# Retimed transposes and copies of the next chunk's first six fields in the chunk tail of a raw-Bass DLRM tower kernel

A Trainium2 kernel in raw Bass, reviewed for correctness before it was run.

## The reference

~~~python
import numpy as np
import jax
import jax.numpy as jnp
def _softmax(x, axis=-1):
    return jax.nn.softmax(x, axis=axis)
def _gelu(x):
    return jax.nn.gelu(x, approximate=True)
def _silu(x):
    return jax.nn.silu(x)
def _sigmoid(x):
    return jax.nn.sigmoid(x)
def _layernorm(x, axis=-1, eps=1e-05):
    m = jnp.mean(x, axis=axis, keepdims=True)
    v = jnp.var(x, axis=axis, keepdims=True)
    return (x - m) / jnp.sqrt(v + eps)
def _scatter_add(tgt, idx, src, axis=0):
    return tgt.at[idx].add(src)
def _segment_sum(src, seg, n):
    return jax.ops.segment_sum(src, seg, n)
kernel_name = 'mk_dlrm_tower_d1_rec_r8_fd3d3f'
def setup_inputs(seed: int=0):
    np.random.seed(seed)
    _w = jnp.asarray
    def _rec_inputs():
        import jax
        import jax.numpy as jnp
        _tk = jax.random.key(seed)
        dense_ctx = jax.random.normal(jax.random.fold_in(_tk, 190), (2048, 16), jnp.float32)
        ids = jnp.stack([jax.random.randint(jax.random.fold_in(_tk, 200 + f), (2048,), 0, v, jnp.int32) for f, v in enumerate([1000, 1000, 1250, 12500, 1250, 125000, 125000, 12500, 12500, 1250, 1000, 1250, 1250, 1250, 12500, 125000, 1250, 1250, 1250, 1000, 1000, 12500, 12500, 1000, 12500, 1000, 1250, 1250, 1250, 1250, 1250, 1250])], axis=1)
        tbl_0 = 0.05 * jax.random.normal(jax.random.fold_in(_tk, 500 + 0), (1000, 64), jnp.float32)
        tbl_1 = 0.05 * jax.random.normal(jax.random.fold_in(_tk, 500 + 1), (1000, 64), jnp.float32)
        tbl_2 = 0.05 * jax.random.normal(jax.random.fold_in(_tk, 500 + 2), (1250, 64), jnp.float32)
        tbl_3 = 0.05 * jax.random.normal(jax.random.fold_in(_tk, 500 + 3), (12500, 64), jnp.float32)
        tbl_4 = 0.05 * jax.random.normal(jax.random.fold_in(_tk, 500 + 4), (1250, 64), jnp.float32)
        tbl_5 = 0.05 * jax.random.normal(jax.random.fold_in(_tk, 500 + 5), (125000, 64), jnp.float32)
        tbl_6 = 0.05 * jax.random.normal(jax.random.fold_in(_tk, 500 + 6), (125000, 64), jnp.float32)
        tbl_7 = 0.05 * jax.random.normal(jax.random.fold_in(_tk, 500 + 7), (12500, 64), jnp.float32)
        tbl_8 = 0.05 * jax.random.normal(jax.random.fold_in(_tk, 500 + 8), (12500, 64), jnp.float32)
        tbl_9 = 0.05 * jax.random.normal(jax.random.fold_in(_tk, 500 + 9), (1250, 64), jnp.float32)
        tbl_10 = 0.05 * jax.random.normal(jax.random.fold_in(_tk, 500 + 10), (1000, 64), jnp.float32)
        tbl_11 = 0.05 * jax.random.normal(jax.random.fold_in(_tk, 500 + 11), (1250, 64), jnp.float32)
        tbl_12 = 0.05 * jax.random.normal(jax.random.fold_in(_tk, 500 + 12), (1250, 64), jnp.float32)
        tbl_13 = 0.05 * jax.random.normal(jax.random.fold_in(_tk, 500 + 13), (1250, 64), jnp.float32)
        tbl_14 = 0.05 * jax.random.normal(jax.random.fold_in(_tk, 500 + 14), (12500, 64), jnp.float32)
        tbl_15 = 0.05 * jax.random.normal(jax.random.fold_in(_tk, 500 + 15), (125000, 64), jnp.float32)
        tbl_16 = 0.05 * jax.random.normal(jax.random.fold_in(_tk, 500 + 16), (1250, 64), jnp.float32)
        tbl_17 = 0.05 * jax.random.normal(jax.random.fold_in(_tk, 500 + 17), (1250, 64), jnp.float32)
        tbl_18 = 0.05 * jax.random.normal(jax.random.fold_in(_tk, 500 + 18), (1250, 64), jnp.float32)
        tbl_19 = 0.05 * jax.random.normal(jax.random.fold_in(_tk, 500 + 19), (1000, 64), jnp.float32)
        tbl_20 = 0.05 * jax.random.normal(jax.random.fold_in(_tk, 500 + 20), (1000, 64), jnp.float32)
        tbl_21 = 0.05 * jax.random.normal(jax.random.fold_in(_tk, 500 + 21), (12500, 64), jnp.float32)
        tbl_22 = 0.05 * jax.random.normal(jax.random.fold_in(_tk, 500 + 22), (12500, 64), jnp.float32)
        tbl_23 = 0.05 * jax.random.normal(jax.random.fold_in(_tk, 500 + 23), (1000, 64), jnp.float32)
        tbl_24 = 0.05 * jax.random.normal(jax.random.fold_in(_tk, 500 + 24), (12500, 64), jnp.float32)
        tbl_25 = 0.05 * jax.random.normal(jax.random.fold_in(_tk, 500 + 25), (1000, 64), jnp.float32)
        tbl_26 = 0.05 * jax.random.normal(jax.random.fold_in(_tk, 500 + 26), (1250, 64), jnp.float32)
        tbl_27 = 0.05 * jax.random.normal(jax.random.fold_in(_tk, 500 + 27), (1250, 64), jnp.float32)
        tbl_28 = 0.05 * jax.random.normal(jax.random.fold_in(_tk, 500 + 28), (1250, 64), jnp.float32)
        tbl_29 = 0.05 * jax.random.normal(jax.random.fold_in(_tk, 500 + 29), (1250, 64), jnp.float32)
        tbl_30 = 0.05 * jax.random.normal(jax.random.fold_in(_tk, 500 + 30), (1250, 64), jnp.float32)
        tbl_31 = 0.05 * jax.random.normal(jax.random.fold_in(_tk, 500 + 31), (1250, 64), jnp.float32)
        _rk = jax.random.fold_in(_tk, 7)
        W_top1 = 0.0441942 * jax.random.normal(jax.random.fold_in(_tk, 801), (512, 512), jnp.float32)
        W_top2 = 0.0441942 * jax.random.normal(jax.random.fold_in(_tk, 802), (512, 256), jnp.float32)
        W_top3 = 0.0625 * jax.random.normal(jax.random.fold_in(_tk, 803), (256, 1), jnp.float32)
        b_top1 = jnp.zeros((512,), jnp.float32)
        b_top2 = jnp.zeros((256,), jnp.float32)
        return (dense_ctx, ids, tbl_0, tbl_1, tbl_2, tbl_3, tbl_4, tbl_5, tbl_6, tbl_7, tbl_8, tbl_9, tbl_10, tbl_11, tbl_12, tbl_13, tbl_14, tbl_15, tbl_16, tbl_17, tbl_18, tbl_19, tbl_20, tbl_21, tbl_22, tbl_23, tbl_24, tbl_25, tbl_26, tbl_27, tbl_28, tbl_29, tbl_30, tbl_31, W_top1, b_top1, W_top2, b_top2, W_top3)
    dense_ctx, ids, tbl_0, tbl_1, tbl_2, tbl_3, tbl_4, tbl_5, tbl_6, tbl_7, tbl_8, tbl_9, tbl_10, tbl_11, tbl_12, tbl_13, tbl_14, tbl_15, tbl_16, tbl_17, tbl_18, tbl_19, tbl_20, tbl_21, tbl_22, tbl_23, tbl_24, tbl_25, tbl_26, tbl_27, tbl_28, tbl_29, tbl_30, tbl_31, W_top1, b_top1, W_top2, b_top2, W_top3 = _rec_inputs()
    def _L0_rec_setup():
        import jax, jax.numpy as jnp
        import numpy as np
        B, F, E = (512, 32, 64)
        P = F * (F - 1) // 2
        key = jax.random.key(seed)
        k1, k2 = jax.random.split(key)
        x = jax.random.normal(k1, (B, F, E), dtype=jnp.float32)
        kernel = jax.random.normal(k2, (E, P, E), dtype=jnp.float32) * 0.05
        return {'x': x, 'kernel': kernel}
    _L0_rec_all = _L0_rec_setup()
    _L0_rec_in = {k: v for k, v in _L0_rec_all.items() if k in ('kernel',)}
    del _L0_rec_all
    return {'dense_ctx': dense_ctx, 'ids': ids, 'tbl_0': tbl_0, 'tbl_1': tbl_1, 'tbl_2': tbl_2, 'tbl_3': tbl_3, 'tbl_4': tbl_4, 'tbl_5': tbl_5, 'tbl_6': tbl_6, 'tbl_7': tbl_7, 'tbl_8': tbl_8, 'tbl_9': tbl_9, 'tbl_10': tbl_10, 'tbl_11': tbl_11, 'tbl_12': tbl_12, 'tbl_13': tbl_13, 'tbl_14': tbl_14, 'tbl_15': tbl_15, 'tbl_16': tbl_16, 'tbl_17': tbl_17, 'tbl_18': tbl_18, 'tbl_19': tbl_19, 'tbl_20': tbl_20, 'tbl_21': tbl_21, 'tbl_22': tbl_22, 'tbl_23': tbl_23, 'tbl_24': tbl_24, 'tbl_25': tbl_25, 'tbl_26': tbl_26, 'tbl_27': tbl_27, 'tbl_28': tbl_28, 'tbl_29': tbl_29, 'tbl_30': tbl_30, 'tbl_31': tbl_31, 'W_top1': W_top1, 'b_top1': b_top1, 'W_top2': W_top2, 'b_top2': b_top2, 'W_top3': W_top3, 'L0_rec_kernel': _L0_rec_in['kernel']}
def reference(dense_ctx, ids, tbl_0, tbl_1, tbl_2, tbl_3, tbl_4, tbl_5, tbl_6, tbl_7, tbl_8, tbl_9, tbl_10, tbl_11, tbl_12, tbl_13, tbl_14, tbl_15, tbl_16, tbl_17, tbl_18, tbl_19, tbl_20, tbl_21, tbl_22, tbl_23, tbl_24, tbl_25, tbl_26, tbl_27, tbl_28, tbl_29, tbl_30, tbl_31, W_top1, b_top1, W_top2, b_top2, W_top3, L0_rec_kernel):
    import jax
    import jax.numpy as jnp
    def _L0_rec_ref(x, kernel):
        import jax, jax.numpy as jnp
        import numpy as np
        B, F, E = (512, 32, 64)
        P = F * (F - 1) // 2
        nf = x.shape[1]
        row_idx, col_idx = np.triu_indices(nf, k=1)
        p = x[:, row_idx, :]
        q = x[:, col_idx, :]
        kp = jnp.einsum('bpe,fpe,bpf->bp', p, kernel, q)
        return kp
    e = jnp.stack([tbl_0[ids[:, 0]], tbl_1[ids[:, 1]], tbl_2[ids[:, 2]], tbl_3[ids[:, 3]], tbl_4[ids[:, 4]], tbl_5[ids[:, 5]], tbl_6[ids[:, 6]], tbl_7[ids[:, 7]], tbl_8[ids[:, 8]], tbl_9[ids[:, 9]], tbl_10[ids[:, 10]], tbl_11[ids[:, 11]], tbl_12[ids[:, 12]], tbl_13[ids[:, 13]], tbl_14[ids[:, 14]], tbl_15[ids[:, 15]], tbl_16[ids[:, 16]], tbl_17[ids[:, 17]], tbl_18[ids[:, 18]], tbl_19[ids[:, 19]], tbl_20[ids[:, 20]], tbl_21[ids[:, 21]], tbl_22[ids[:, 22]], tbl_23[ids[:, 23]], tbl_24[ids[:, 24]], tbl_25[ids[:, 25]], tbl_26[ids[:, 26]], tbl_27[ids[:, 27]], tbl_28[ids[:, 28]], tbl_29[ids[:, 29]], tbl_30[ids[:, 30]], tbl_31[ids[:, 31]]], axis=1)
    z = _L0_rec_ref(e, L0_rec_kernel)
    z = z.reshape(z.shape[0], -1)
    h = jnp.concatenate([z, dense_ctx], axis=1)
    h = jnp.maximum(h @ W_top1 + b_top1, 0.0)
    h = jnp.maximum(h @ W_top2 + b_top2, 0.0)
    y = h @ W_top3
    return y
_drawn_inputs = setup_inputs
def setup_inputs(seed=0):
    import zlib
    import numpy as np
    out = dict(_drawn_inputs(seed))
    spreads = {'b_top1': (0.0, 0.1), 'b_top2': (0.0, 0.1)}
    factors = {'tbl_0': 6.411,
     'tbl_1': 6.147,
     'tbl_2': 5.83,
     'tbl_3': 5.56,
     'tbl_4': 4.783,
     'tbl_5': 6.163,
     'tbl_6': 5.811,
     'tbl_7': 4.851,
     'tbl_8': 5.701,
     'tbl_9': 5.501,
     'tbl_10': 5.629,
     'tbl_11': 5.298,
     'tbl_12': 5.386,
     'tbl_13': 5.036,
     'tbl_14': 5.854,
     'tbl_15': 5.466,
     'tbl_16': 5.235,
     'tbl_17': 5.766,
     'tbl_18': 5.137,
     'tbl_19': 5.536,
     'tbl_20': 5.433,
     'tbl_21': 5.701,
     'tbl_22': 5.942,
     'tbl_23': 5.769,
     'tbl_24': 5.762,
     'tbl_25': 5.344,
     'tbl_26': 5.616,
     'tbl_27': 5.485,
     'tbl_28': 6.007,
     'tbl_29': 5.548,
     'tbl_30': 5.655,
     'tbl_31': 6.104}
    for name, (base, spread) in spreads.items():
        noise = np.random.default_rng([zlib.crc32(name.encode()), seed]).standard_normal(out[name].shape)
        drawn = base * np.exp(spread * noise) if base else spread * noise
        out[name] = jnp.asarray(drawn.astype(out[name].dtype))
    for name, factor in factors.items():
        out[name] = (out[name] * factor).astype(out[name].dtype)
    return out
~~~

## The kernel before

This version passed the check below.

~~~python
from contextlib import ExitStack
import concourse.bass as bass
from concourse import mybir
F32 = mybir.dt.float32
F32R = mybir.dt.float32r
I32 = mybir.dt.int32
ALU = mybir.AluOpType
ACT = mybir.ActivationFunctionType
P = 128
BATCH, FIELDS, E = 2048, 32, 64
PAIRS = FIELDS * (FIELDS - 1) // 2
DENSE, H1, H2 = 16, 512, 256
CHUNK = 512
CHUNKS = BATCH // CHUNK
SUBS = CHUNK // P
GROUPS = FIELDS // 2
ROW_SLOTS = 8
TWICE_SLOTS = 2
SPLIT_SLOTS = 5
PROD_SLOTS = 4
RAW_UNDER = 9
STAGE_SLOTS = GROUPS - 1 - RAW_UNDER
AHEAD = 6
FIRST_AHEAD = 5
DOUBLED_AHEAD = 2
EARLY_AT = {6: 0, 7: 1, 8: 3, 9: 4, 10: 6, 11: 8}
GATHERED_AT = {5: 1, 6: 1, 7: 3, 8: 3, 9: 6, 10: 7, 11: 10, 12: 11, 13: 14, 14: 17, 15: 20}
NEXT_AT = [3, 5, 8, 10, 12, 14]
WARM = {0: 24, 1: 7, 2: 12, 3: 12, 4: 12, 6: 9, 7: 3, 8: 9, 10: 3}
DELAY = 1
FIRST_STAGES = [6, 11, 15, 19, 24, 28]
FIELD_STAGES = {5: 4, 6: 3, 7: 4, 8: 3, 9: 3, 10: 3, 11: 3}
UNIT_STAGES = 0.5
KT = H1 // P
OT = H1 // P
HT = H2 // P
SEL_ROWS = 32
LAST_ROWS = SEL_ROWS - DENSE // 4
def plan_units():
    units = []
    for g in range(1, GROUPS):
        if g % 2:
            units.append(("diag", g // 2))
        units += [("full", a, g) for a in range(g)]
    return units
UNITS = plan_units()
NU = len(UNITS)
UNIT_COLS = [3 * E if u[0] == "diag" else 4 * E for u in UNITS]
COL_OF = [sum(UNIT_COLS[:n]) for n in range(NU)]
KW_COLS = sum(UNIT_COLS)
STAGE_COLS = 8 * E
STAGES = -(-KW_COLS // STAGE_COLS)
UNIT_AT = {u: n for n, u in enumerate(UNITS)}
GROUP_OF = [2 * u[1] + 1 if u[0] == "diag" else u[2] for u in UNITS]
def sum_plan():
    return [(n, x) for n, u in enumerate(UNITS) for x in range(1 if u[0] == "diag" else 2)]
SUMS = sum_plan()
PER_TILE = 4 * SEL_ROWS // 2
def pairs_of(n, x):
    u = UNITS[n]
    if u[0] == "diag":
        return [(4 * u[1], 4 * u[1] + 1), (4 * u[1] + 2, 4 * u[1] + 3)]
    return [(2 * u[1], 2 * u[2] + x), (2 * u[1] + 1, 2 * u[2] + x)]
def plan_slots():
    group_slots = {1: (2, 4), 2: (0, 3), 3: (1, 2), 4: (4, 0), 5: (3, 1), 6: (2, 4)}
    slots = [None, 1]
    for g in range(1, GROUPS):
        slots += group_slots.get(g, (0, 3) if g % 2 else (1, 2))
    return slots
SLOT_OF = plan_slots()
def last_unit_of(f):
    return UNIT_AT[("diag", f // 4)] if f % 4 == 1 else UNIT_AT[("full", f // 2 - 1, f // 2)]
def slot_free_after(f):
    for before in range(f - 1, max(0, f - FIELDS), -1):
        if SLOT_OF[before % FIELDS] == SLOT_OF[f % FIELDS]:
            return last_unit_of(before) if before < FIELDS else None
    return None
def plan_events(early, start, end):
    after = {}
    for f in range(start, end):
        before = f // 2 - 1
        if f in early:
            at = early[f]
        elif f >= FIELDS:
            at = UNIT_AT[("full", 0, GROUPS - 1)] + NEXT_AT[f - FIELDS]
        elif before > 6:
            at = UNIT_AT[("full", 0, before)] + (before // 2 if f % 2 else 1)
        else:
            at = GROUP_OF.index(before) + (2 if f % 2 else 0)
        after.setdefault(at, []).append(f)
    events = []
    for n in range(NU):
        events += [("unit", n)] + [("prep", f) for f in after.get(n, [])]
    return events
def plan_vector_events(events):
    at, unit = {}, 0
    for kind, n in events:
        if kind == "unit":
            unit = n
        else:
            at[n] = unit
    order = [e for e in events if e[0] == "unit"]
    for f in reversed(at):
        group_starts = GROUP_OF.index(f // 2) if f < FIELDS else NU
        late = max(at[f], min(at[f] + DELAY, group_starts - 2, at.get(f + 2, NU)))
        order.insert(order.index(("unit", late)) + 1, ("prep", f))
    return order
def plan_sums(events):
    at, issued = [], 0
    for kind, n in events:
        ready = sum(s[0] <= n - 2 for s in SUMS) if kind == "unit" else 0
        todo = []
        while ready - issued >= 4:
            todo += range(issued, issued + 4)
            issued += 4
        if kind == "unit" and issued < sum(s[0] <= n - PROD_SLOTS + 1 for s in SUMS):
            todo += range(issued, ready)
            issued = ready
        at.append(todo)
    return at, list(range(issued, len(SUMS)))
class Plan:
    def __init__(self, early, start, end):
        self.events = plan_events(early, start, end)
        self.vector_events = plan_vector_events(self.events)
        self.sums_at, self.sums_left = plan_sums(self.events)
FIRST = Plan(GATHERED_AT, FIRST_AHEAD, FIELDS + AHEAD)
MIDDLE = Plan(EARLY_AT, AHEAD, FIELDS + AHEAD)
LAST = Plan(EARLY_AT, AHEAD, FIELDS)
def stages_of(n):
    return -(-(COL_OF[n] + UNIT_COLS[n]) // STAGE_COLS)
def plan_stages():
    done, count = {}, FIRST_STAGES[-1]
    for kind, n in FIRST.events[:FIRST.events.index(("prep", 2 * RAW_UNDER))]:
        if kind == "prep":
            count += FIELD_STAGES.get(n, 0)
        elif n > GATHERED_AT[max(FIELD_STAGES)]:
            count += UNIT_STAGES
        done[kind, n] = min(STAGES, int(count))
    done[kind, n] = STAGES
    return done
STAGES_DONE = plan_stages()
Z_LOADS = 5
MLP_LOADS = 2 + 4 + (CHUNKS - 1) * Z_LOADS
def tower_kernel(nc, ids, dense_t, k_units, w1, b1, w2, b2, w3, tables, y_out):
    ctx = ExitStack()
    with ctx:
        def sb(name, shape, dt=F32):
            return ctx.enter_context(nc.sbuf_tensor(name, shape, dt))
        def ps(name, shape):
            return ctx.enter_context(nc.psum_tensor(name, shape, F32))
        def sem(name):
            return ctx.enter_context(nc.semaphore(name))
        kw_at = -(-nc.sbuf_base // 32) * 32
        kw = sb("kw", [P, KW_COLS], F32R)
        x_pair_at = -(-nc.sbuf_base // 32) * 32
        x_pair = sb("x_pair", [P, GROUPS - 1, CHUNK])
        z_out = sb("z_out", [P, CHUNK])
        x_high = sb("x_high", [P, SPLIT_SLOTS, CHUNK], F32R)
        x_low = sb("x_low", [P, SPLIT_SLOTS, CHUNK], F32R)
        prod = sb("prod", [P, PROD_SLOTS, 2, CHUNK])
        rows = sb("rows", [P, ROW_SLOTS, SUBS, E])
        rows_twice = sb("rows_twice", [P, TWICE_SLOTS, SUBS, 2, E])
        idx = sb("idx", [P, 2, FIELDS // 2 * SUBS], I32)
        ident = sb("ident", [P, P])
        sel = sb("sel", [P, 2 * SEL_ROWS])
        b1_sb = sb("b1_sb", [P, OT])
        b2_sb = sb("b2_sb", [P, HT])
        w3_sb = sb("w3_sb", [P, HT])
        k_raw = nc.alloc_sbuf_tensor_at("k_raw", [P, STAGE_SLOTS, STAGE_COLS], F32,
                                        offset=x_pair_at + RAW_UNDER * CHUNK * 4)
        taken = [kw_at]
        def over_kw(name, shape):
            t = nc.alloc_sbuf_tensor_at(name, shape, F32, offset=taken[0])
            n = 4
            for d in shape[1:]:
                n *= d
            taken[0] += n
            return t
        z_in = over_kw("z_in", [P, CHUNKS, KT, CHUNK])
        w1_sb = over_kw("w1_sb", [P, KT, H1])
        w2_sb = over_kw("w2_sb", [P, OT, H2])
        units_under_loads = sum(4 * col < taken[0] - kw_at for col in COL_OF)
        h1_sb = over_kw("h1_sb", [P, CHUNKS, OT, CHUNK])
        h2_sb = over_kw("h2_sb", [P, CHUNKS, HT, CHUNK])
        y_sb = over_kw("y_sb", [P, CHUNK])
        assert taken[0] - kw_at <= KW_COLS * 4
        z_dram = nc.dram_tensor("z_scratch", [CHUNKS, KT, P, CHUNK], F32, kind="Internal").ap()
        t_ps = [ps(f"t_ps{i}", [P, 2, CHUNK]) for i in range(2)]
        z_ps = [ps(f"z_ps{i}", [P, CHUNK]) for i in range(2)]
        xt_ps = [ps(f"xt_ps{i}", [P, CHUNK]) for i in range(2)]
        idx_landed = [sem(f"idx_landed{i}") for i in range(2)]
        rows_landed = [sem(f"rows_landed{i}") for i in range(ROW_SLOTS)]
        k_landed = [sem(f"k_landed{i}") for i in range(STAGE_SLOTS)]
        small_landed = sem("small_landed")
        zeros_set = sem("zeros_set")
        ident_set = sem("ident_set")
        sel_zeros_set = sem("sel_zeros_set")
        sel_set = sem("sel_set")
        field_turn = sem("field_turn")
        rows_doubled = sem("rows_doubled")
        xt_ready = sem("xt_ready")
        x_copied = sem("x_copied")
        x_ready = sem("x_ready")
        k_high = sem("k_high")
        k_ready = sem("k_ready")
        t_ready = sem("t_ready")
        prod_ready = sem("prod_ready")
        prod_used = sem("prod_used")
        z_copied = sem("z_copied")
        z_stored = sem("z_stored")
        mlp_landed = sem("mlp_landed")
        z_last_landed = sem("z_last_landed")
        h1_summed = sem("h1_summed")
        h1_ready = sem("h1_ready")
        h2_summed = sem("h2_summed")
        h2_ready = sem("h2_ready")
        y_summed = sem("y_summed")
        y_ready = sem("y_ready")
        y_stored = sem("y_stored")
        block = ctx.enter_context(nc.Block())
        @block.sync
        def _(sp):
            def load_idx(c, half):
                sp.dma_start(idx[:, half, :], ids[c, half]).then_inc(idx_landed[half], 16)
            for half in range(2):
                load_idx(0, half)
            for s in range(STAGES):
                slot = s % STAGE_SLOTS
                if s >= STAGE_SLOTS:
                    sp.wait_ge(k_ready, s - STAGE_SLOTS + 1)
                lo, hi = s * STAGE_COLS, min((s + 1) * STAGE_COLS, KW_COLS)
                sp.dma_start(k_raw[:, slot, 0:hi - lo], k_units[:, lo:hi]).then_inc(k_landed[slot], 16)
                if s == 4:
                    sp.dma_start(b1_sb[:, :], b1).then_inc(small_landed, 16)
                    sp.dma_start(b2_sb[:, :], b2).then_inc(small_landed, 16)
                    sp.dma_start(w3_sb[:, :], w3).then_inc(small_landed, 16)
            def store_z(c, k):
                sp.wait_ge(z_copied, c * KT + k + 1)
                sp.dma_start(z_dram[c, k], z_out[:, :]).then_inc(z_stored, 16)
            def next_idx(c, half):
                sp.wait_ge(rows_doubled, c * FIELDS + (half + 1) * (FIELDS // 2))
                load_idx(c + 1, half)
            def load_z(c, landed):
                sp.dma_start(z_in[:, c, 0:KT - 1, :], z_dram[c, 0:KT - 1].rearrange("k p b -> p k b")
                             ).then_inc(landed, 16)
                for q in range(4):
                    own = slice(SEL_ROWS * q, SEL_ROWS * q + LAST_ROWS)
                    sp.dma_start(z_in[own, c, KT - 1, :], z_dram[c, KT - 1, own, :]).then_inc(landed, 16)
            with sp.Fori(0, CHUNKS - 1) as c:
                store_z(c, 0)
                next_idx(c, 0)
                store_z(c, 1)
                store_z(c, 2)
                next_idx(c, 1)
                store_z(c, 3)
            store_z(CHUNKS - 1, 0)
            store_z(CHUNKS - 1, 1)
            sp.wait_ge(t_ready, (CHUNKS - 1) * NU + units_under_loads)
            sp.wait_ge(z_stored, (CHUNKS - 1) * KT * 16)
            sp.dma_start(w1_sb[:, :, :], w1).then_inc(mlp_landed, 16)
            sp.dma_start(w2_sb[:, :, :], w2).then_inc(mlp_landed, 16)
            for q in range(4):
                sp.dma_start(z_in[SEL_ROWS * q + LAST_ROWS:SEL_ROWS * (q + 1), :, KT - 1, :],
                             dense_t[q * (DENSE // 4):(q + 1) * (DENSE // 4), :].rearrange("d (c b) -> d c b", c=CHUNKS)
                             ).then_inc(mlp_landed, 16)
            for c in range(CHUNKS - 1):
                load_z(c, mlp_landed)
            store_z(CHUNKS - 1, 2)
            store_z(CHUNKS - 1, 3)
            sp.wait_ge(z_stored, CHUNKS * KT * 16)
            load_z(CHUNKS - 1, z_last_landed)
            sp.wait_ge(y_ready, 1)
            sp.dma_start(y_out, y_sb[0:P:SEL_ROWS, :]).then_inc(y_stored, 16)
            sp.wait_ge(y_stored, 16)
        @block.gpsimd
        def _(pool):
            nc.gpsimd.memset(ident[:, :], 0.0).then_inc(zeros_set, 1)
            pool.wait_ge(zeros_set, 1)
            nc.gpsimd.affine_select(out=ident[:, :], in_=ident[:, :], compare_op=ALU.not_equal, fill=1.0,
                                    base=0, pattern=[[-1, P]], channel_multiplier=1).then_inc(ident_set, 1)
            def gather(c, f, first):
                half, at = f // (FIELDS // 2), f % (FIELDS // 2)
                if at == 0:
                    pool.wait_ge(idx_landed[half], c * 16 + 16)
                if not first or f >= ROW_SLOTS:
                    pool.wait_ge(rows_doubled, c * FIELDS + f - ROW_SLOTS + 1)
                pool.sem_inc(field_turn, 1)
                for t in range(SUBS):
                    nc.gpsimd.indirect_dma_start(
                        out=rows[:, f % ROW_SLOTS, t, :], out_offset=None, in_=tables[f],
                        in_offset=bass.IndirectOffsetOnAxis(ap=idx[:, half, at * SUBS + t:at * SUBS + t + 1], axis=0),
                    ).then_inc(rows_landed[f % ROW_SLOTS], 16)
            for f in range(FIELDS):
                gather(0, f, True)
            with pool.Fori(1, CHUNKS) as c:
                for f in range(FIELDS):
                    gather(c, f, False)
        @block.scalar
        def _(act):
            def double_rows(c, f):
                gathers = (c * (FIELDS // ROW_SLOTS) + f // ROW_SLOTS + 1) * SUBS
                act.wait_ge(rows_landed[f % ROW_SLOTS], gathers * 16)
                nc.scalar.activation(rows_twice[:, f % TWICE_SLOTS, :, :, :],
                                     rows[:, f % ROW_SLOTS, :, None, :].to_broadcast([P, SUBS, 2, E]),
                                     ACT.Copy).then_inc(rows_doubled, 1)
            def split_high(s):
                act.wait_ge(k_landed[s % STAGE_SLOTS], 16 * (s // STAGE_SLOTS + 1))
                lo, hi = s * STAGE_COLS, min((s + 1) * STAGE_COLS, KW_COLS)
                nc.scalar.activation(kw[:, lo:hi], k_raw[:, s % STAGE_SLOTS, 0:hi - lo], ACT.Copy).then_inc(k_high, 1)
            def copy_field(c, f, first):
                act.wait_ge(xt_ready, c * FIELDS + f + 1)
                xt, g = xt_ps[f % 2], f % FIELDS // 2
                side = slice(64, 128) if f % 2 else slice(0, 64)
                if first and f == 2 * RAW_UNDER:
                    act.wait_ge(k_ready, STAGES)
                if f >= FIELDS:
                    act.wait_ge(prod_ready, c * NU + UNIT_AT[("full", g, GROUPS - 1)] + 1)
                if f % FIELDS == 0:
                    nc.scalar.activation(x_pair[side, g, :], xt[side, :], ACT.Copy).then_inc(x_copied, 1)
                    return
                if g < GROUPS - 1:
                    nc.scalar.activation(x_pair[side, g, :], xt[side, :], ACT.Copy)
                elif f == FIELDS - 1:
                    act.wait_ge(z_stored, (c * KT + KT - 1) * 16)
                    nc.scalar.activation(z_out[side, :], xt[side, :], ACT.Copy)
                if f >= AHEAD and slot_free_after(f) is not None:
                    act.wait_ge(t_ready, c * NU + slot_free_after(f) + 1)
                nc.scalar.activation(x_high[:, SLOT_OF[f % FIELDS], :], xt[:, :], ACT.Copy).then_inc(x_copied, 1)
            def copy_z(c, k, first):
                last_sum = min((k + 1) * PER_TILE, len(SUMS)) - 1
                act.wait_ge(prod_used, c * NU + SUMS[last_sum][0] + 1)
                if not first or k >= 1:
                    act.wait_ge(z_stored, (c * KT + k) * 16)
                nc.scalar.activation(z_out[:, :], z_ps[k % 2][:, :], ACT.Copy).then_inc(z_copied, 1)
            def chunk(c, plan):
                first = plan is FIRST
                staged, issued, copied = FIRST_STAGES[-1], 0, 0
                for todo, (kind, n) in zip(plan.sums_at, plan.events):
                    if kind == "prep":
                        copy_field(c, n, first)
                        if plan is not LAST or n + DOUBLED_AHEAD < FIELDS:
                            double_rows(c, n + DOUBLED_AHEAD)
                    while first and staged < STAGES_DONE.get((kind, n), 0):
                        split_high(staged)
                        staged += 1
                    if copied < (issued - 1) // PER_TILE:
                        copy_z(c, copied, first)
                        copied += 1
                    issued += len(todo)
                for k in range(copied, KT):
                    copy_z(c, k, first)
            def split_first(f):
                for s in range(FIRST_STAGES[f - 1] if f else 0, FIRST_STAGES[f]):
                    split_high(s)
            split_first(0)
            for f in range(DOUBLED_AHEAD):
                double_rows(0, f)
            for f in range(FIRST_AHEAD):
                copy_field(0, f, True)
                split_first(f + 1)
                double_rows(0, f + DOUBLED_AHEAD)
            chunk(0, FIRST)
            with act.Fori(1, CHUNKS - 1) as c:
                chunk(c, MIDDLE)
            chunk(CHUNKS - 1, LAST)
            def relu_1(n):
                for o in range(OT):
                    act.wait_ge(h1_summed, n * OT + o + 1)
                    nc.scalar.activation(h1_sb[:, n, o, :], t_ps[o // 2][:, o % 2, :], ACT.Relu,
                                         bias=b1_sb[:, o:o + 1]).then_inc(h1_ready, 1)
            def relu_2(n):
                for o in range(HT):
                    act.wait_ge(h2_summed, n * HT + o + 1)
                    nc.scalar.activation(h2_sb[:, n, o, :], z_ps[o][:, :], ACT.Relu,
                                         bias=b2_sb[:, o:o + 1]).then_inc(h2_ready, 1)
            act.wait_ge(small_landed, 48)
            relu_1(0)
            with act.Fori(1, CHUNKS) as n:
                relu_1(n)
                relu_2(n - 1)
            relu_2(CHUNKS - 1)
        @block.vector
        def _(dve):
            def split_low(s):
                lo, hi = s * STAGE_COLS, min((s + 1) * STAGE_COLS, KW_COLS)
                dve.wait_ge(k_high, s + 1)
                nc.vector.tensor_tensor(kw[64:128, lo:hi], k_raw[64:128, s % STAGE_SLOTS, 0:hi - lo],
                                        kw[64:128, lo:hi].bitcast(F32), ALU.subtract).then_inc(k_ready, 1)
            def low_part(c, f):
                dve.wait_ge(x_copied, c * FIELDS + f + 1)
                if f % FIELDS == 0:
                    dve.sem_inc(x_ready, 1)
                    return
                slot = SLOT_OF[f % FIELDS]
                nc.vector.tensor_tensor(x_low[:, slot, :], xt_ps[f % 2][:, :], x_high[:, slot, :].bitcast(F32),
                                        ALU.subtract).then_inc(x_ready, 1)
            def multiply(c, n, first):
                dve.wait_ge(t_ready, c * NU + n + 1)
                if not first or n >= PROD_SLOTS:
                    dve.wait_ge(prod_used, c * NU + n - PROD_SLOTS + 1)
                if UNITS[n][0] == "diag":
                    h = UNITS[n][1]
                    x_odd = x_pair[64:128, 2 * h + 1, :] if 2 * h + 1 < GROUPS - 1 else z_out[64:128, :]
                    nc.vector.tensor_tensor(prod[0:64, n % PROD_SLOTS, 0, :], t_ps[n % 2][0:64, 0, :],
                                            x_pair[0:64, 2 * h, :], ALU.mult)
                    nc.vector.tensor_tensor(prod[64:128, n % PROD_SLOTS, 0, :], t_ps[n % 2][64:128, 0, :],
                                            x_odd, ALU.mult).then_inc(prod_ready, 1)
                else:
                    x_i = x_pair[:, UNITS[n][1]:UNITS[n][1] + 1, :].to_broadcast([P, 2, CHUNK])
                    nc.vector.tensor_tensor(prod[:, n % PROD_SLOTS, :, :], t_ps[n % 2][:, :, :], x_i,
                                            ALU.mult).then_inc(prod_ready, 1)
            def chunk(c, plan):
                first = plan is FIRST
                staged = FIRST_STAGES[-1]
                for kind, n in plan.vector_events:
                    if kind == "unit":
                        multiply(c, n, first)
                    else:
                        low_part(c, n)
                    while first and staged < STAGES_DONE.get((kind, n), 0):
                        split_low(staged)
                        staged += 1
            nc.vector.memset(sel[:, :], 0.0).then_inc(sel_zeros_set, 1)
            dve.wait_ge(sel_zeros_set, 1)
            nc.vector.memset(sel[0:64, SEL_ROWS - 2:SEL_ROWS - 1], 1.0).then_inc(sel_set, 1)
            nc.vector.memset(sel[64:128, SEL_ROWS - 1:SEL_ROWS], 1.0).then_inc(sel_set, 1)
            for f in range(FIRST_AHEAD):
                for s in range(FIRST_STAGES[f - 1] if f else 0, FIRST_STAGES[f]):
                    split_low(s)
                low_part(0, f)
            for s in range(FIRST_STAGES[FIRST_AHEAD - 1], FIRST_STAGES[FIRST_AHEAD]):
                split_low(s)
            chunk(0, FIRST)
            with dve.Fori(1, CHUNKS - 1) as c:
                chunk(c, MIDDLE)
            chunk(CHUNKS - 1, LAST)
            dve.wait_ge(y_summed, 1)
            nc.vector.tensor_copy(y_sb[:, :], xt_ps[0][:, :]).then_inc(y_ready, 1)
        @block.tensor
        def _(pe):
            def transpose(c, f, first):
                pe.wait_ge(rows_doubled, c * FIELDS + f + 1)
                if not first or f >= 2:
                    pe.wait_ge(x_ready, c * FIELDS + f - 1)
                for t in range(SUBS):
                    last = nc.tensor.transpose(xt_ps[f % 2][:, t * P:(t + 1) * P],
                                               rows_twice[:, f % TWICE_SLOTS, t, :, :].rearrange("p a e -> p (a e)"),
                                               ident[:, :])
                last.then_inc(xt_ready, 1)
            def keep_warm(products):
                for _ in range(products):
                    nc.tensor.matmul(z_ps[1][:, 0:P], ident[:, :], ident[:, :], start=True, stop=True)
            def contract(c, n, first):
                u = UNITS[n]
                if not first or n >= 2:
                    pe.wait_ge(prod_ready, c * NU + n - 1)
                if n == 0 or GROUP_OF[n] != GROUP_OF[n - 1]:
                    pe.wait_ge(x_ready, c * FIELDS + 2 * GROUP_OF[n] + 2)
                if first:
                    pe.wait_ge(k_ready, stages_of(n))
                for x in range(2):
                    diag = u[0] == "diag"
                    at = COL_OF[n] + (E if diag else P) * x
                    k_part = kw[:, at:at + P]
                    out = t_ps[n % 2][:, 0 if diag else x, :]
                    slot = SLOT_OF[4 * u[1] + 1 + x if diag else 2 * u[2] + x]
                    nc.tensor.matmul(out, k_part, x_high[:, slot, :], start=not (diag and x), stop=False)
                    last = nc.tensor.matmul(out, k_part, x_low[:, slot, :], start=False, stop=not (diag and not x))
                last.then_inc(t_ready, 1)
            def sum_over_e(c, m, first):
                n, x = SUMS[m]
                k, q, r = m // PER_TILE, m % 4, m % PER_TILE // 4
                if m % PER_TILE == 0 and not (first and k < 2):
                    pe.wait_ge(z_copied, c * KT + k - 1)
                if x == 0:
                    pe.wait_ge(prod_ready, c * NU + n + 1)
                mm = nc.tensor.matmul(z_ps[k % 2][SEL_ROWS * q:SEL_ROWS * (q + 1), :],
                                      sel[:, SEL_ROWS - 2 - 2 * r:2 * SEL_ROWS - 2 - 2 * r], prod[:, n % PROD_SLOTS, x, :],
                                      start=r == 0, stop=m + 4 >= len(SUMS) or r == PER_TILE // 4 - 1)
                if m == len(SUMS) - 1 or SUMS[m + 1][0] != n:
                    mm.then_inc(prod_used, 1)
            def chunk(c, plan):
                first = plan is FIRST
                for todo, (kind, n) in zip(plan.sums_at, plan.events):
                    if kind == "unit":
                        contract(c, n, first)
                    else:
                        if first:
                            keep_warm(WARM.get(n, 0))
                        transpose(c, n, first)
                    for m in todo:
                        sum_over_e(c, m, first)
                for m in plan.sums_left:
                    sum_over_e(c, m, first)
            pe.wait_ge(ident_set, 1)
            pe.wait_ge(sel_set, 2)
            for f in range(FIRST_AHEAD):
                keep_warm(WARM.get(f, 0))
                transpose(0, f, True)
            chunk(0, FIRST)
            with pe.Fori(1, CHUNKS - 1) as c:
                chunk(c, MIDDLE)
            chunk(CHUNKS - 1, LAST)
            def layer_1(n, first):
                for o in range(OT):
                    if not first:
                        pe.wait_ge(h1_ready, (n - 1) * OT + o + 1)
                    for k in range(KT):
                        last = nc.tensor.matmul(t_ps[o // 2][:, o % 2, :], w1_sb[:, k, o * P:(o + 1) * P],
                                                z_in[:, n, k, :], start=k == 0, stop=k == KT - 1)
                    last.then_inc(h1_summed, 1)
            def layer_2(n, first):
                pe.wait_ge(h1_ready, (n + 1) * OT)
                for o in range(HT):
                    if not first:
                        pe.wait_ge(h2_ready, (n - 1) * HT + o + 1)
                    for k in range(OT):
                        last = nc.tensor.matmul(z_ps[o][:, :], w2_sb[:, k, o * P:(o + 1) * P], h1_sb[:, n, k, :],
                                                start=k == 0, stop=k == OT - 1)
                    last.then_inc(h2_summed, 1)
            def layer_3():
                pe.wait_ge(h2_ready, CHUNKS * HT)
                for k in range(HT):
                    for n in range(CHUNKS):
                        last = nc.tensor.matmul(xt_ps[0][SEL_ROWS * n:SEL_ROWS * (n + 1), :],
                                                w3_sb[:, k:k + 1].to_broadcast([P, SEL_ROWS]), h2_sb[:, n, k, :],
                                                start=k == 0, stop=k == HT - 1)
                last.then_inc(y_summed, 1)
            pe.wait_ge(mlp_landed, 16 * MLP_LOADS)
            pe.wait_ge(z_copied, CHUNKS * KT - 1)
            layer_1(0, True)
            layer_1(1, False)
            pe.wait_ge(z_copied, CHUNKS * KT)
            layer_2(0, True)
            with pe.Fori(2, CHUNKS - 1) as n:
                layer_1(n, False)
                layer_2(n - 1, False)
            pe.wait_ge(z_last_landed, 16 * Z_LOADS)
            layer_1(CHUNKS - 1, False)
            for n in range(CHUNKS - 2, CHUNKS):
                layer_2(n, False)
            pe.wait_ge(small_landed, 48)
            layer_3()
def kernel(**inputs):
    import numpy as np
    import concourse.bacc as bacc
    from concourse.bass_utils import run_bass_kernel_spmd
    ids = np.asarray(inputs["ids"])
    by_chunk = ids.reshape(CHUNKS, SUBS, P, 2, FIELDS // 2).transpose(0, 3, 2, 4, 1)
    by_chunk = by_chunk.reshape(CHUNKS, 2, P, FIELDS // 2 * SUBS)
    pair_at = {}
    for n, (i, j) in enumerate(zip(*np.triu_indices(FIELDS, k=1))):
        pair_at[int(i), int(j)] = n
    k = np.asarray(inputs["L0_rec_kernel"])
    parts, zeros = [], np.zeros((E, E), k.dtype)
    for n, u in enumerate(UNITS):
        if u[0] == "diag":
            first, second = (k[:, pair_at[pair]] for pair in pairs_of(n, 0))
            parts += [first, zeros, second.T]
        else:
            parts += [k[:, pair_at[pair]] for x in range(2) for pair in pairs_of(n, x)]
    w1 = np.asarray(inputs["W_top1"])
    order = np.zeros((KT, 4, SEL_ROWS), np.int64)
    for m, (n, x) in enumerate(SUMS):
        for y, pair in enumerate(pairs_of(n, x)):
            order[m // PER_TILE, m % 4, 2 * (m % PER_TILE // 4) + y] = pair_at[pair]
    order[KT - 1, :, LAST_ROWS:] = PAIRS + np.arange(DENSE).reshape(4, DENSE // 4)
    def tiles(a, n):
        return np.ascontiguousarray(a.reshape(n, P, -1).transpose(1, 0, 2))
    arrays = {
        "ids": by_chunk,
        "dense_t": np.asarray(inputs["dense_ctx"]).T,
        "k_units": np.tile(np.concatenate(parts, axis=1), (2, 1)),
        "w1": tiles(w1[order.reshape(-1)], KT),
        "b1": np.asarray(inputs["b_top1"]).reshape(OT, P).T,
        "w2": tiles(np.asarray(inputs["W_top2"]), OT),
        "b2": np.asarray(inputs["b_top2"]).reshape(HT, P).T,
        "w3": np.asarray(inputs["W_top3"]).reshape(HT, P).T,
    }
    arrays |= {f"tbl_{f}": np.asarray(inputs[f"tbl_{f}"]) for f in range(FIELDS)}
    arrays = {name: np.ascontiguousarray(a) for name, a in arrays.items()}
    nc = bacc.Bacc("TRN2", target_bir_lowering=False, num_devices=1)
    ap = {name: nc.dram_tensor(f"{name}_dram", a.shape, mybir.dt.from_np(a.dtype), kind="ExternalInput").ap()
          for name, a in arrays.items()}
    y = nc.dram_tensor("y_dram", (CHUNKS, CHUNK), F32, kind="ExternalOutput").ap()
    tower_kernel(nc, ap["ids"], ap["dense_t"], ap["k_units"], ap["w1"], ap["b1"], ap["w2"], ap["b2"], ap["w3"],
                 [ap[f"tbl_{f}"] for f in range(FIELDS)], y)
    r = run_bass_kernel_spmd(nc, [{f"{name}_dram": a for name, a in arrays.items()}], core_ids=[0])
    return r.results[0]["y_dram"].reshape(BATCH, 1)
~~~

## The change

The kernel prepares the first six fields of the next batch chunk (transpose, copy, high/low split) while the last group of pair units of the current chunk is still being contracted. The new `NEXT_AT` spaces these six preparations evenly, every second unit. The last four therefore come one unit earlier, and the final transpose no longer sits behind the last contraction. ACT, DVE and PE derive their order from the same `Plan`, so the one list moves the work consistently.

~~~diff
--- before.py
+++ after.py
@@ -24,9 +24,9 @@
 FIRST_AHEAD = 5
 DOUBLED_AHEAD = 2
 EARLY_AT = {6: 0, 7: 1, 8: 3, 9: 4, 10: 6, 11: 8}
 GATHERED_AT = {5: 1, 6: 1, 7: 3, 8: 3, 9: 6, 10: 7, 11: 10, 12: 11, 13: 14, 14: 17, 15: 20}
-NEXT_AT = [3, 5, 8, 10, 12, 14]
+NEXT_AT = [3, 5, 7, 9, 11, 13]
 WARM = {0: 24, 1: 7, 2: 12, 3: 12, 4: 12, 6: 9, 7: 3, 8: 9, 10: 3}
 DELAY = 1
 FIRST_STAGES = [6, 11, 15, 19, 24, 28]
 FIELD_STAGES = {5: 4, 6: 3, 7: 4, 8: 3, 9: 3, 10: 3, 11: 3}
~~~

## The check

The check is the build for the chip, then a run in the instruction-level simulator with its race detector on. The run must end, and the outputs must be finite and agree with the reference within bounds. The ways it can end:

A. it passes
B. a data race: two accesses to the same memory (SBUF, PSUM or DRAM) that nothing orders, a PSUM bank conflict among them
C. a semaphore race: a wait that different increments can meet, or an increment or clear that is not ordered with a wait and can change what the wait sees
D. deadlock or hang: instructions wait on each other for ever, whether the build finds the cycle, the simulator stops, or the run times out
E. NaN or inf turns up in an output or on the way
F. wrong values: finite, but they differ from the reference by more than the check allows
G. a read of memory that was never written or still holds another tile's data, or an access out of bounds
H. the build refuses the kernel: no space, an operand or instruction that the hardware rules do not allow, or a check of the builder such as low-precision accumulation
I. the chip stops the program with an error

## The review, before the run

**What moves.** There are 128 units, and `UNIT_AT[("full", 0, 15)]` is 113. Fields 32..37 were prepared after units 116, 118, 121, 123, 125 and 127. They now come after 116, 118, 120, 122, 124 and 126. `LAST` ends at field 31, and `STAGES_DONE` stops at field 18, so only the tails of `FIRST` and `MIDDLE` change. `plan_sums` yields sums only on unit events, so each unit's sum list is the same.

**DVE order.** `late = max(at[f], min(at[f] + DELAY, group_starts - 2, at.get(f + 2, NU)))` gives 117, 119, 121, 123, 125 and 126 for fields 32..37. The tail reads: multiply 125, low_part 36, multiply 126, low_part 37, multiply 127. Fields stay in ascending order, so the counts on `x_ready` and `x_copied` keep their meaning.

**Least trusted place: field 36.**
- It takes slot 0, last held by field 30, so `slot_free_after(36)` is unit 127.
- ACT therefore blocks in `copy_field(36)` on `t_ready >= c*NU + 128`, and DVE blocks behind it in `low_part(36)`.
- PE must reach the end of unit 127 without either engine. `contract(127)` waits `prod_ready >= c*NU + 126`, which is multiply 0..125. Multiply 125 precedes `low_part(36)` on DVE, so the wait can be met.
- One unit earlier, multiply 125 would sit behind `low_part(36)` and the three engines would lock. The margin is now zero, but the order holds.

**Everything else PE needs before unit 127.**
- `transpose(36)`, after unit 124, needs low_part 34, which follows multiply 121.
- `transpose(37)`, after unit 126, needs `x_ready` 36 (low_part 35, after multiply 123). It also needs `rows_doubled` 38, which ACT issues after `copy_field(35)` and before it blocks.
- Multiply 125 needs `prod_used` 122, units 0..121. The second test in `plan_sums` forces those out by the event of unit 124.
- Sums issued at event 126 touch units up to 124 only.
- The `z_copied` waits inside a chunk are at m = 0, 64, 128 and 192 (in `FIRST` only at 128 and 192). Sum 192 lies in group 14 (sums 189..216), long before the block.

**After unit 127.** ACT copies 36, doubles row 38 and copies 37; its transpose is already done. Multiplies 126 and 127 need `prod_used` 123 and 124, already issued by event 127. `sums_left` then drains, and `copy_z(c, 3)` follows on ACT. The next chunk's `contract(0)` needs multiply 126, and its `transpose(6)` needs low_part 36. Both are reachable.

**Buffers.**
- `x_pair[g]`, g = 0..2: overwritten only after `prod_ready` passes units 113, 114 and 115, their last readers.
- `x_high`/`x_low` slots of fields 33..37 are 1, 2, 4, 0, 3. The `t_ready` waits cover units 111, 112, diag 3, 127 and 127. DVE's `x_low` write is ordered through `x_copied`.
- `xt_ps[f % 2]`: rewritten only after `x_ready` counts field f-2, which follows both its ACT and DVE reads. No bank is shared at once.
- `rows_twice`: `double_rows(f+2)` follows `copy_field(f)`, which waited for the transpose of f.
- `rows`: the gather for next-chunk field 5 needs `rows_doubled` c*32+30, and field 6 needs c*32+31. Both are already met, and index loads are unchanged.
- `t_ps` and `prod` rotation: waits unchanged, one `prod_ready` increment per unit.
- `z_out`: field 31 and `copy_z` do not move.

**Semaphores.** Increment totals per chunk are the same, and each moved counter has one incrementing engine in program order.

**Shapes and numerics.** Nothing differs in operands, accumulation order or start flags. All waits are absolute counts, so loop trips 1 and 2 behave alike.

**Chances.** A 93%, B 2%, C 1%, D 3%, E 0%, F 0.5%, G 0.3%, H 0.1%, I 0.1%.

Forecast: A

## The result

The version passed the check.

## An earlier try

An earlier version of this change deadlocked:

~~~text
DeadlockException: Deadlock detected!
simulate(): machine quiescent with 8 timeline(s) still parked — deadlock:
  core 0 I-1615: parked on SemWait { wait: SyncWait { sync_type: semaphore, id: 128, ant_name: Some("t_ready"), wait_mode: sem_ge_imm, wait_value: Some(128), wait_reg: None }, receive_overhead_ns: 8 }
  core 0 I-1617: parked on DeviceAcquire { device: Engine { engine: Activation, component: WAIT_STAGE }, role: OTHER, parts: DeviceParts { mask: 65535, mode: 0 } }
  core 0 I-1619: parked on DeviceAcquire { device: Engine { engine: Activation, component: WAIT_STAGE }, role: OTHER, parts: DeviceParts { mask: 65535, mode: 0 } }
  core 0 I-2839: parked on SemWait { wait: SyncWait { sync_type: semaphore, id: 124, ant_name: Some("x_copied"), wait_mode: sem_ge_imm, wait_value: Some(37), wait_reg: None }, receive_overhead_ns: 7 }
  core 0 I-2841: parked on DeviceAcquire { device: Engine { engine: DVE, component: WAIT_STAGE }, role: OTHER, parts: DeviceParts { mask: 65535, mode: 0 } }
  core 0 I-5553: parked on SemWait { wait: SyncWait { sync_type: semaphore, id: 129, ant_name: Some("prod_ready"), wait_mode: sem_ge_imm, wait_value: Some(126), wait_reg: None }, receive_overhead_ns: 12 }
[cut]
~~~

From that version to this one:

~~~diff
--- before.py
+++ after.py
@@ -25,7 +25,7 @@
 DOUBLED_AHEAD = 2
 EARLY_AT = {6: 0, 7: 1, 8: 3, 9: 4, 10: 6, 11: 8}
 GATHERED_AT = {5: 1, 6: 1, 7: 3, 8: 3, 9: 6, 10: 7, 11: 10, 12: 11, 13: 14, 14: 17, 15: 20}
-NEXT_AT = [2, 4, 6, 8, 10, 13]
+NEXT_AT = [3, 5, 7, 9, 11, 13]
 WARM = {0: 24, 1: 7, 2: 12, 3: 12, 4: 12, 6: 9, 7: 3, 8: 9, 10: 3}
 DELAY = 1
 FIRST_STAGES = [6, 11, 15, 19, 24, 28]
~~~

## Why

The version passed. The change moves four of the six preparations in the tails of `FIRST` and `MIDDLE`; the risk is a circular wait around field 36.

**Field 36, the tightest place.**
- Field 36 takes slot 0, last held by field 30. `slot_free_after(36)` is therefore `UNIT_AT[("full", 14, 15)]`, unit 127.
- In chunk 0, ACT waits in `copy_field` through `act.wait_ge(t_ready, c * NU + slot_free_after(f) + 1)`, which is `t_ready` >= 128. DVE waits in `low_part(36)` for `x_copied` >= 37, which that copy posts.
- PE posts `t_ready` 128 at the end of `contract(127)`. Before that it passes `pe.wait_ge(prod_ready, c * NU + n - 1)`, which is 126, the count after multiply 125.
- In DVE order, `plan_vector_events` gives field 36 (`at` 124) `late` = max(124, min(125, 126, 128)) = 125. Multiply 125 comes first and `low_part(36)` second, so 126 is reached before DVE blocks.

**The earlier try decides this.** With `NEXT_AT = [2, 4, 6, 8, 10, 13]`, field 36 has `at` 123 and `late` 124. In DVE code order `low_part(36)` then precedes multiply 125. On ACT the slot wait precedes the copy that posts `x_copied` 37. On PE the `prod_ready` wait of `contract(127)` precedes the matmuls that post `t_ready` 128.

So ACT waits for PE, PE for multiply 125, and DVE cannot reach multiply 125 because it waits for ACT. The message shows these three waits: `t_ready` at 128, `x_copied` at 37, `prod_ready` at 126. All three are chunk 0 values. That 126 belongs to `contract(127)`: the only other wait for it on PE is the sum of unit 125, issued after that contraction. Moving the fifth entry from 10 to 11 puts `low_part(36)` behind multiply 125.

The version before the change had `at` 125 and `late` 126, so one further multiply stood ahead. That spare unit is now gone.

**Other waits PE must pass before unit 127.**
- `transpose(37)`, after unit 126, needs `x_ready` 36, posted by `low_part(35)` after multiply 123. It also needs `rows_doubled` 38, posted by `double_rows(c, 37)`, which follows `copy_field(35)` and precedes the blocked copy.
- Multiply 125 needs `prod_used` 122. The test `issued < sum(s[0] <= n - PROD_SLOTS + 1 for s in SUMS)` has those sums issued by the event of unit 124.
- Sums at the event of unit 126 touch units up to 124, so they need at most multiply 124.

**Reuse of buffers.** `x_pair` groups 0 to 2 are overwritten after `prod_ready` covers units 113, 114 and 115, their last readers. `x_high` is guarded by the `t_ready` wait. `x_low` follows through `x_copied`, which ACT posts after that wait. `xt_ps[f % 2]` is rewritten once `x_ready` counts field f-2, after both reads. These lines did not change, and the race detector reported nothing.

**What the evidence does not settle.** The earlier try differs in five entries, so the run alone does not isolate the fifth; the parked values and the count do. It stopped in chunk 0, so a deadlock in a `MIDDLE` trip was never seen. A list with only the fifth entry set to 10 was not run. No timing is shown.

## On a chip

The order that avoids the deadlock rests on semaphore counts in the code and does not depend on timing, so it should carry over to a chip; no chip run is shown, and nothing shows whether the new spacing is faster. The Trainium skill, "PSUM — Partial Sum Buffer", says two engines that access one bank and quadrant at once raise an error even when both only read, so the chip also relies on `x_copied` keeping the ACT and DVE reads of `xt_ps` apart.

## The review in hindsight

The forecast of A was right. The step that decided it was working out `late` for field 36 and placing it in the DVE order: "Multiply 125 precedes `low_part(36)` on DVE, so the wait can be met." The review then set that against `contract(127)` and its need for `prod_ready` 126.

It also named the neighbouring failure: "One unit earlier, multiply 125 would sit behind `low_part(36)` and the three engines would lock." The earlier try is that case, with waits on `t_ready` 128, `x_copied` 37 and `prod_ready` 126.

It did not stop at the one cycle. It checked what else PE must pass before unit 127: the transposes of 36 and 37, the `prod_used` count and the `z_copied` waits. The counts for the transposes and `prod_used` agree with the code. No flaw that bears on the forecast shows in it.

## What to carry to other kernels

When work that waits for a buffer slot is moved earlier in a static schedule, find the instruction that frees the slot and list everything that instruction needs from the blocked engines. Each of those items must stand before the blocking wait in its own engine's program order. Here, by the count, one unit in the place of field 36 separates a pass from a deadlock, so the position should be counted on every engine; a derived order such as `plan_vector_events` can place it differently from the list that was edited.
